# A change to a kernel

A Trainium2 kernel in raw Bass. Each change is traced through the code before it is run; then its result is given, and at the end why.

## The inputs

From the reference program:

~~~python
kernel_name = 'mk_seq_postln_d1_jaxref_r4_9fe9e4'
~~~

The reference program's inputs, by name, type and shape:

~~~text
L0_attn_X: float32 [8, 512, 256]
L0_attn_Wq: float32 [512, 256]
L0_attn_Wk: float32 [512, 256]
L0_attn_Wv: float32 [512, 256]
L0_attn_Wo: float32 [256, 512]
L0_attn_lq1: float32 [16, 16]
L0_attn_lk1: float32 [16, 16]
L0_attn_lq2: float32 [16, 16]
L0_attn_lk2: float32 [16, 16]
L0_attn_rms_scale: float32 [32]
L0_ffn_norm_gamma: float32 [256]
L0_ffn_slot_norm_gamma: float32 [256]
L0_ffn_slot_embeds: float32 [8, 128, 256]
L0_ffn_w1: float32 [8, 256, 1024]
L0_ffn_b1: float32 [8, 1024]
L0_ffn_w2: float32 [8, 1024, 256]
L0_ffn_b2: float32 [8, 256]
~~~

## The kernel

This version passes the check below. Parts that the changes do not touch are left out, as marked.

~~~python
import numpy as np
import concourse.bass as bass
from concourse import mybir
from contextlib import ExitStack
F32 = mybir.dt.float32
F32R = mybir.dt.float32r
ALU = mybir.AluOpType
ACT = mybir.ActivationFunctionType
AX = mybir.AxisListType
DBG = None
NB, N, D = 8, 512, 256
H, DH, DV = 16, 16, 32
E, S, HID = 8, 128, 1024
M = E * S
HD = H * DV
P = 128
NT, DC, HG = N // P, D // P, HD // P
STEPS = 2 * HG
HC = HID // P
# ... lines 20 to 30 stand in the diff
    assert not any(queues.values()), queues
    return out
def phase1_schedules():
# ... lines 34 to 46 stand in the diff
            "p": values(s - 1), "B": exponentials(s), "a": score(s + 2) if s + 2 < STEPS else [],
            "T": [("T", s + 1, 0)], "S": [("SQ", s // 2 - 1, 0)] if s and s % 2 == 0 else []})
# ... lines 49 to 68 stand in the diff
    return "act" if unit[0] == "SL" or unit[1] % 2 == 0 else "dve"
def read_by(units, reader, who, upto):
# ... lines 71 to 75 left out
A_PIECES = []
# ... lines 77 to 82 stand in the diff
        def sem(name):
            return ctx.enter_context(nc.semaphore(name))
# ... lines 85 to 88 left out
        def keep(name, shape, dt=F32):
            tensor, top[0] = place(name, shape, dt, top[0])
# ... lines 91 to 97 stand in the diff
        head_mean = keep("head_mean", [P, DV])
        head_rows = keep("head_rows", [P, P])
        neg_lam = keep("neg_lam", [P, HG])
        w_qk = [keep(f"w_qk{hl}", [P, 2, DC, HD], F32R) for hl in range(2)]
        w_v = [keep(f"w_v{hl}", [P, DC, HD], F32R) for hl in range(2)]
        w_o = [keep(f"w_o{hl}", [P, HG, D], F32R) for hl in range(2)]
        sn_t = [keep(f"sn_t{hl}", [P, DC, M], F32R) for hl in range(2)]
        gamma = keep("gamma", [P, D])
        q_stack = keep("q_stack", [P, H, N], F32R)
        k_stack = keep("k_stack", [P, H, N], F32R)
        v_sb = keep("v_sb", [P, NT, HD])
        xn_t = [keep(f"xn_t{hl}", [P, DC, N], F32R) for hl in range(2)]
        x_raw = keep("x_raw", [P, DC, N])
        x_res = keep("x_res", [P, NT, D])
        m_col = keep("m_col", [P, STEPS, 16])
# ... lines 113 to 119 stand in the diff
        at = p_at
        x_t, stage, on, disp, e_c, xn = [], [], [], [], [], []
# ... lines 122 to 142 left out
        o_sq, a2 = place("o_sq", [P, HG, N], F32, a2)
# ... lines 144 to 148 left out
        ed_t, a3 = place("ed_t", [P, 4, N], F32, a3)
        assert max(a2, a3) <= nc.sbuf_usable_end, (max(a2, a3), nc.sbuf_usable_end)
        raw_at = p_at
        w_qk_raw, raw_at = place("w_qk_raw", [P, 2, DC, HD], F32, raw_at)
        w_v_raw, raw_at = place("w_v_raw", [P, DC, HD], F32, raw_at)
        w_o_raw, raw_at = place("w_o_raw", [P, HG, D], F32, raw_at)
        slot_raw, raw_at = place("slot_raw", [P, E, D], F32, raw_at)
        slot_n, raw_at = place("slot_n", [P, E, D], F32, raw_at)
        slot_gamma, raw_at = place("slot_gamma", [P, D], F32, raw_at)
        rms_col, raw_at = place("rms_col", [P, 1], F32, raw_at)
        lam_in, raw_at = place("lam_in", [P, 4, HG, DH], F32, raw_at)
# ... lines 160 to 166 stand in the diff
        sl_scr = nc.dram_tensor("sl_scr", [E, DC, P, NB, S], F32, **({"kind": DBG} if DBG else {})).ap()
        eo_scr = nc.dram_tensor("eo_scr", [NB, S, E, D], F32, **({"kind": DBG} if DBG else {})).ap()
# ... lines 169 to 190 stand in the diff
                n = [0]
                def link(ins):
# ... lines 193 to 204 stand in the diff
                lo_part(v, w_v[1][:], w_v_raw[:], w_v[0][:])
                link(v.tensor_scalar(w_o_raw[:], w_o_raw[:], rms_col[:, 0:1], 1.0 - LAMBDA_INIT,
# ... lines 207 to 252 stand in the diff
                for k, (c, g) in enumerate(SN_UNITS):
# ... lines 254 to 272 left out
        def ahead(i):
            return isinstance(i, int)
        def w_seq(i, kind, a, b=0):
            return (W_FIRST if ahead(i) else W_UNITS).index((kind, a, b))
        def s_seq(kind, a, b=0):
            return S_UNITS.index((kind, a, b))
# ... lines 279 to 296 stand in the diff
            return w_by(i, n, "dve", w_dve, W_DVE)
# ... lines 298 to 308 stand in the diff
            return u_act, i * U_ACT + read_by(U_UNITS, u_reader, "act", n) + START
        def u_free(i, n):
# ... lines 311 to 319 stand in the diff
            def _(pe):
                mm = nc.tensor.matmul
                def products(out, pairs):
                    for k, (stationary, moving) in enumerate(pairs):
                        last = mm(out, stationary, moving, start=k == 0, stop=k == len(pairs) - 1)
                    return last
                def turn(i, schedule):
                    for kind, a, b in schedule:
# ... lines 328 to 359 left out
                        elif kind == "T":
# ... lines 361 to 364 left out
                            nc.tensor.transpose(w_unit(i, n)[0:16, 0:P], m_col[:, a, :], ident[:])\
                                .then_inc(w_ready, 1)
                        elif kind == "B":
                            if b == 0:
                                pe.wait_ge(m_row_in[a % 2], 64 * i + 16 * (a // 2 + 1))
# ... lines 370 to 388 stand in the diff
                                unit, col = p_piece(h, b)
                                q0 = P * b
# ... lines 391 to 397 left out
                        elif kind == "MS":
                            n = w_seq(i, kind, a)
# ... lines 400 to 413 stand in the diff
                        elif kind == "WO":
# ... lines 415 to 425 left out
                        elif kind == "XNT":
# ... lines 427 to 433 left out
                            last.then_inc(w_ready, 1)
                        elif kind == "L2":
                            n = s_seq(kind, a)
# ... lines 437 to 456 stand in the diff
                                pe.wait_ge(*w_free(i, n))
                            pe.wait_ge(ed_ready, i * E + a + 1)
# ... lines 459 to 476 left out
            def _(sp):
                def turn(i, schedule):
                    for kind, a, b in schedule:
# ... lines 480 to 488 left out
                        elif kind == "QK":
                            sp.wait_ge(*w_by_dve(i, w_seq(i, kind, a) + 1))
                            qk, hg, pos = a // HG, a % HG, QK_ORDER.index(a)
                            sp.dma_start(qk_scr[qk, :, P * hg:P * hg + P, :].rearrange("l p n -> p l n"),
                                         stage[pos % 3][:].bitcast(F32)).then_inc(stage_out[pos % 3], 16)
                            if pos in (1, 7):
# ... lines 495 to 502 stand in the diff
                                    view = qk_scr[q].rearrange("l (h m r) n -> l m r h n", m=2, r=DH)
# ... lines 504 to 521 left out
                        elif kind == "SL":
                            sp.wait_ge(*u_by_act(i, u_seq(kind, a, b) + 1))
                            sp.nop(nofuse=True)
                            sp.dma_start(
# ... lines 526 to 532 stand in the diff
                                         e_c[a % 2][:]).then_inc(ec_out[a % 2], 16)
# ... lines 534 to 550 left out
            def _(act):
                ac = nc.scalar.activation
                def turn(i, schedule):
                    for kind, a, b in schedule:
# ... lines 555 to 566 left out
                        elif kind == "T":
                            act.wait_ge(*w_made(i, n))
                            ac(m_row[:, a % 2, :], w_unit(i, n)[0:16, 0:P], ACT.Copy).then_inc(w_act, 1)
                        elif kind == "B":
                            n = s_seq(kind, a, b)
# ... lines 572 to 579 stand in the diff
                                act.wait_ge(o_squared, i * HG + a // 2 + START)
                            act.wait_ge(u_ready, i * NU + n + 1)
                            ac(o_tmp[:, 0 if kind == "PVS" else 1, :], u_bank(n), ACT.Copy)\
                                .then_inc(u_act, 1)
                        elif kind == "SQ":
                            act.wait_ge(o_ready, i * HG + a + 1)
                            ac(o_sq[:, a, :], o_sq[:, a, :], ACT.Square, scale=EPS ** 0.5)
# ... lines 587 to 616 stand in the diff
                                    act.wait_ge(stage_out[k], 16 * (i + 2) * STAGE_USES[k])
                            act.wait_ge(*w_made(i, n))
                            ac(disp[0][:, :, P * a:P * a + P], w_unit(i, n).rearrange("p (k m) -> p k m", m=P),
                               ACT.Copy).then_inc(td_hi, 1)
                        elif kind == "SL":
                            n = u_seq(kind, a, b)
                            if a:
# ... lines 624 to 631 stand in the diff
            @block.gpsimd
            def _(pool):
                g = nc.gpsimd
                def turn(i, schedule):
                    for kind, a, b in schedule:
# ... lines 637 to 653 stand in the diff
                                .then_inc(o_squared, 1)
# ... lines 655 to 665 left out
                pool.sem_inc(o_squared, START)
                turn(-1, FIRST)
                with pool.Fori(0, NB) as i:
                    turn(i, TURN)
# ... lines 670 to 676 stand in the diff
                        n_links[0] += 1
                        ins.then_inc(chain_d, 1)
                        dve.wait_ge(chain_d, i * LINKS + n_links[0])
                    for kind, a, b in schedule:
# ... lines 681 to 711 left out
                        elif kind == "PVV" and a % 2 and b == NT - 1:
# ... lines 713 to 715 left out
                            v.scalar_tensor_tensor(o_tmp[:, 0, :], u_bank(n), neg_lam[:, hg:hg + 1],
                                                   o_tmp[:, 0, :], ALU.mult, ALU.mult).then_inc(u_dve, 1)
                            dve.wait_ge(*u_by_dve(i, n + 1))
                            v.tensor_tensor(o_sb[:, hg, :], o_tmp[:, 0, :], o_tmp[:, 1, :], ALU.add)\
# ... lines 720 to 727 stand in the diff
                                .then_inc(w_dve, 1)
                            dve.wait_ge(*w_by_dve(i, n + 1))
                            link(v.tensor_copy(on[0][:, a, :], o_sb[:, a, :]))
                            lo_part(v, on[1][:, a, :], o_sb[:, a, :], on[0][:, a, :]).then_inc(on_ready, 1)
# ... lines 732 to 769 left out
                        elif kind == "LN":
                            dve.wait_ge(xn_ready, 2 * i + 1)
                            link(v.tensor_copy(xn[0][:], xn_f[:]))
                            lo_part(v, xn[1][:], xn_f[:], xn[0][:]).then_inc(xn_ready, 1)
                        elif kind == "XNT":
# ... lines 775 to 800 stand in the diff
                        elif kind == "TD":
                            hi, lo = (disp[hl][:, :, P * a:P * a + P] for hl in range(2))
                            dve.wait_ge(td_hi, i * E + a + 1)
# ... lines 804 to 843 left out
        PAIR_ORDER = []
        for k in range(2):
# ... lines 846 to 854 stand in the diff
        raws = [(w1_raw, w1_p), (sl_raw, sl_p), (w2_raw, w2_p)]
# ... lines 856 to 896 left out
                def products(out, pairs):
                    for q, (stationary, moving) in enumerate(pairs):
                        last = mm(out, stationary, moving, start=q == 0, stop=q == len(pairs) - 1)
                    return last
# ... lines 901 to 1003 left out
        ec_loaded = [sem(f"ec_loaded{k}") for k in range(2)]
        eo_loaded = [sem(f"eo_loaded{k}") for k in range(2)]
# ... lines 1006 to 1014 stand in the diff
            with fori(0, NB // 2 - 1) as i:
# ... lines 1016 to 1019 left out
        with nc.Block() as block:
# ... lines 1021 to 1089 left out
            def _(act):
                def work(batch, k, pair, order):
# ... lines 1092 to 1097 stand in the diff
                            act.wait_ge(te_ready, E * b + u + 1)
# ... lines 1099 to 1145 left out
        return np.repeat(x.reshape(HG, 4, DH).transpose(1, 0, 2), DV, axis=0)
# ... lines 1147 to 1150 left out
        "w_qk": np.stack([tiled(L0_attn_Wq.T), tiled(L0_attn_Wk.T)], axis=1),
        "w_v": tiled(L0_attn_Wv.T), "w_o": tiled(L0_attn_Wo.T),
        "lam_in": np.stack([per_head(x) for x in (L0_attn_lq1, L0_attn_lq2, L0_attn_lk1, L0_attn_lk2)], 1),
        "rms_col": np.tile(L0_attn_rms_scale, 4)[:, None],
# ... lines 1155 to 1162 left out
        "head_rows": np.tile(np.kron(np.eye(4), np.eye(DV // 4, 1) @ np.ones((1, DV))), (HG, 1))
# ... lines 1164 to 1178 left out
~~~

## The check

Each version is built for the chip and then run in the instruction-level simulator with its race detector on. The run must end, and the outputs must be finite and agree with the reference within bounds. A version can fail by a data race, a semaphore race, a deadlock, NaN or inf, wrong values, a read of memory that it has not written, or a refusal by the build. The simulator fills memory that was never written with NaN and refuses most reads of bytes that still belong to an earlier tile.

## Change 1, to the kernel above

~~~diff
--- before.py
+++ after.py
@@ -20,11 +20,14 @@
 LAMBDA_INIT = 0.8
 EPS = 1e-5
 NEG = -1e30
+S_START = 3
 START = 1
 PARTS = ((0, 0), (0, 1), (1, 0))
-STEP_ORDER = "aBaBaapaBBTapBaSapapaapppp"
-LAST_ORDER = "pppppppBpXqqBqBBBppppppppqSqmqmqqmmmvmwwnvfffnfvfnxxf21v2DD2DD2fffDfsfDff1sf1DfffDfffffsfff1sfffff"
+STEP_ORDER = "aBBBBaapaaBBBBTapBBaSapapaapppp"
+LAST_ORDER = ("ppppppppXBqBBqBBBBqBBBppppppppqSqqmqmmqmmvwwnvfffnfvxxfnf22v"
+              "fr2rD1frD2frD2cfrDsf12rDftc2rDfs12rDffDfscf1fsffcffff")
 QK_ORDER = [k for hg in range(HG) for k in (hg, HG + hg)]
+B_UNITS = 10
 def woven(order, queues):
     queues = {letter: list(units) for letter, units in queues.items()}
     out = [queues[letter].pop(0) for letter in order if queues[letter]]
@@ -34,13 +37,13 @@
     def score(s):
         return [("A", s, u) for u in range(10)]
     def exponentials(s):
-        return [("B", s, u) for u in range(5)]
+        return [("B", s, u) for u in range(B_UNITS)]
     def values(s):
         return [(kind, s, j) for kind in ("PVS", "PVV") for j in range(NT)] if s >= 0 else []
     def units(kind, count):
         return [(kind, k, 0) for k in range(count)]
     x_split, projections, v_units = [("XS", 0, 0)], [("QK", k, 0) for k in QK_ORDER], units("VP", NT)
-    first = [("XL", 0, 0)] + x_split + projections + v_units + score(0) + score(1) + [("T", 0, 0)]
+    first = [("XL", 0, 0)] + x_split + projections + v_units + score(0) + [("T", 0, 0)] + score(1)
     turn = [("XL", 0, 0)]
     for s in range(STEPS - 1):
         turn += woven(STEP_ORDER, {
@@ -49,20 +52,22 @@
     last = STEPS - 1
     turn += woven(LAST_ORDER, {
         "p": values(last - 1) + values(last), "B": exponentials(last), "S": [("SQ", HG - 1, 0)],
-        "X": x_split, "q": projections, "v": v_units, "f": score(0) + score(1),
-        "m": units("MS", 2) + units("MB", HG), "n": units("LN", 3), "w": units("WO", 2),
-        "x": units("XNT", DC), "2": units("L2", 4), "1": units("L1", NT), "D": units("TD", E),
+        "X": x_split, "t": [("T", 0, 0)], "q": projections, "v": v_units, "f": score(0) + score(1),
+        "m": units("MS", 1) + units("MB", HG), "n": units("LN", 3), "w": units("WO", 2),
+        "x": units("XNT", DC), "2": units("L2", E), "r": units("DN", E), "1": units("L1", NT),
+        "c": units("CN", NT), "D": units("TD", E),
         "s": [("SL", a, b) for a in range(2) for b in range(DC)]})
-    return first, turn + [("T", 0, 0)]
+    return first, turn
 FIRST, TURN = phase1_schedules()
 W_READER = {"QK": "dve", "VP": "act", "A": "dve", "T": "act", "MS": "act", "MB": "dve",
             "WO": "dve", "XNT": "dve", "TD": "dve"}
 W_FIRST, W_UNITS = ([x for x in units if x[0] in W_READER] for units in (FIRST, TURN))
-S_UNITS = [x for x in TURN if x[0] in ("B", "L2", "L1")]
+S_UNITS = [(kind, a, b + half) for kind, a, b in TURN if kind in ("B", "L2", "L1")
+           for half in range(2 if kind == "L1" else 1)]
 U_UNITS = [x for x in TURN if x[0] == "SL" or (x[0] in ("PVS", "PVV") and x[2] == NT - 1)]
 NW, NS, NU = len(W_UNITS), len(S_UNITS), len(U_UNITS)
-assert NW % 2 == 0 and NS % 2 == 0 and NU % 2 == 0
-assert W_FIRST[-2:] == W_UNITS[-2:]
+assert NW % 3 == 0 and NS % 3 == 0 and NU % 2 == 0
+assert W_FIRST[-3:] == W_UNITS[-3:]
 def w_reader(unit):
     return W_READER[unit[0]]
 def u_reader(unit):
@@ -77,6 +82,10 @@
 for _a in range(4):
     A_PIECES += [[(_a, 3, 0)], [(_a, 2, 0), (_a, 0, 384)]]
 A_PIECES += [[(0, 1, 0), (1, 1, 256)], [(2, 1, 0), (3, 1, 256)]]
+def b_pieces(u):
+    if u < 8:
+        return [(u // 2, 0, 0)] if u % 2 else [(u // 2, 1, 0), (u // 2, 3, 384)]
+    return [(2 * (u - 8) + k, 2, 256 * k) for k in range(2)]
 def layer(nc, t, out, stop_after=3):
     ctx = ExitStack()
     with ctx:
@@ -91,7 +100,6 @@
             return tensor
         ident = keep("ident", [P, P])
         powers = keep("powers", [P, 8])
-        eps_col = keep("eps_col", [P, 1])
         base = top[0]
         ones = keep("ones", [P, DV])
         mask_a = keep("mask_a", [P, N])
@@ -113,7 +121,7 @@
         m_row = keep("m_row", [16, 2, P], F32R)
         stat = keep("stat", [P, NT, 6])
         aggr = keep("aggr", [P, NT, 2])
-        small = keep("small", [P, 64])
+        small = keep("small", [P, 80])
         sumsq = keep("sumsq", [P, NT])
         p_at = top[0]
         p_sb = [keep(f"p_sb{k}", [P, 5, 1024]) for k in range(2)]
@@ -160,7 +168,6 @@
         lam_sum, raw_at = place("lam_sum", [P, 2, HG], F32, raw_at)
         assert raw_at <= nc.sbuf_usable_end
         psum = ctx.enter_context(nc.psum_tensor("psum", [P, 8, 512], F32))
-        W, SR, U = psum[:, 0:2, :], psum[:, 2:6, :], psum[:, 6:8, :]
         qk_scr = nc.dram_tensor("qk_scr", [2, 2, HD, N], F32, **({"kind": DBG} if DBG else {})).ap()
         x_scr = nc.dram_tensor("x_scr", [NB, P, NT, D], F32, **({"kind": DBG} if DBG else {})).ap()
         ec_scr = nc.dram_tensor("ec_scr", [NB, NT, P, M], F32, **({"kind": DBG} if DBG else {})).ap()
@@ -169,22 +176,26 @@
         start_scr = nc.dram_tensor("start_scr", [2, 16, 16], F32).ap()
         def lo_part(eng, lo, src, hi):
             return eng.tensor_tensor(lo, src, hi.bitcast(F32), ALU.subtract)
-        const_in, pro_dve, pro_pool, pro_act, pro_pe = (
-            sem(x) for x in ("const_in", "pro_dve", "pro_pool", "pro_act", "pro_pe"))
-        loads = [(ident, t["ident"]), (mask_a, t["mask_a"]), (head_mean, t["head_mean"]), (head_rows, t["head_rows"]), (gamma, t["gamma"]),
-                 (w_qk_raw, t["w_qk"]), (w_v_raw, t["w_v"]), (w_o_raw, t["w_o"]), (slot_raw, t["slot"]),
-                 (slot_gamma, t["slot_gamma"]), (rms_col, t["rms_col"]), (lam_in, t["lam_in"])]
+        slot_in, const_in, pro_dve, pro_pool, pro_const, pro_act, pro_pe = (
+            sem(x) for x in ("slot_in", "const_in", "pro_dve", "pro_pool", "pro_const", "pro_act", "pro_pe"))
+        slot_loads = [(slot_raw, t["slot"]), (slot_gamma, t["slot_gamma"]), (ident, t["ident"])]
+        const_loads = [(w_qk_raw, t["w_qk"]), (w_v_raw, t["w_v"]), (lam_in, t["lam_in"]),
+                       (w_o_raw, t["w_o"]), (rms_col, t["rms_col"]), (mask_a, t["mask_a"]),
+                       (head_mean, t["head_mean"]), (head_rows, t["head_rows"]), (gamma, t["gamma"])]
         SN_UNITS = [(c, g) for c in range(DC) for g in range(2)]
         def sn_bank(n):
             return psum[:, n, :]
-        slot_ready, squares_ready = 13, 10
+        squares_ready, slot_ready, dots_ready = 1, 4, 6
         with nc.Block() as block:
             @block.sync
             def _(sp):
-                for dst, src in loads:
+                for dst, src in slot_loads:
+                    sp.dma_start(dst[:], src).then_inc(slot_in, 16)
+                for dst, src in const_loads:
                     sp.dma_start(dst[:], src).then_inc(const_in, 16)
-                sp.wait_ge(pro_dve, 2)
-                sp.wait_ge(const_in, 16 * len(loads))
+                sp.wait_ge(pro_pool, 3)
+                sp.wait_ge(slot_in, 16 * len(slot_loads))
+                sp.wait_ge(const_in, 16 * len(const_loads))
             @block.vector
             def _(dve):
                 v = nc.vector
@@ -193,12 +204,27 @@
                     n[0] += 1
                     ins.then_inc(pro_dve, 1)
                     dve.wait_ge(pro_dve, n[0])
-                link(v.memset(k_stack[:].bitcast(F32), -1.0))
-                link(v.memset(q_stack[:].bitcast(F32), 0.0))
                 v.memset(ones[:], 1.0)
-                dve.wait_ge(const_in, 16 * len(loads))
+                dve.wait_ge(slot_in, 16 * len(slot_loads))
+                for e in range(E):
+                    ins = v.tensor_tensor_reduce(
+                        out=slot_n[:, e], in0=slot_raw[:, e], in1=slot_raw[:, e], scale=1.0, scalar=0.0,
+                        op0=ALU.mult, op1=ALU.add, accum_out=small[:, e:e + 1])
+                link(ins)
+                assert n[0] == squares_ready
+                dve.wait_ge(pro_pool, 1)
+                link(v.tensor_scalar(small[:, 8:16], small[:, 8:16], 1e-12, float(D) ** -0.5,
+                                     ALU.max, ALU.mult))
+                link(v.reciprocal(small[:, 16:24], small[:, 8:16]))
+                for e in range(E):
+                    ins = v.scalar_tensor_tensor(slot_n[:, e], slot_raw[:, e], small[:, 16 + e:17 + e],
+                                                 slot_gamma[:], ALU.mult, ALU.mult)
+                link(ins)
+                assert n[0] == slot_ready
+                dve.wait_ge(const_in, 16 * len(const_loads))
                 link(v.tensor_tensor(lam_in[:, 0:2], lam_in[:, 0:2], lam_in[:, 2:4], ALU.mult))
                 link(v.reduce_sum(lam_sum[:], lam_in[:, 0:2], AX.X))
+                assert n[0] == dots_ready
                 v.tensor_copy(w_qk[0][:], w_qk_raw[:])
                 link(v.tensor_copy(w_v[0][:], w_v_raw[:]))
                 lo_part(v, w_qk[1][:], w_qk_raw[:], w_qk[0][:])
@@ -207,46 +233,33 @@
                                      ALU.mult, ALU.mult))
                 link(v.tensor_copy(w_o[0][:], w_o_raw[:]))
                 lo_part(v, w_o[1][:], w_o_raw[:], w_o[0][:])
-                dve.wait_ge(pro_act, 1)
+                for k, (c, g) in enumerate(SN_UNITS):
+                    dve.wait_ge(pro_act, 1 + k)
+                    lo_part(v, sn_t[1][:, c, 512 * g:512 * g + 512], sn_bank(k),
+                            sn_t[0][:, c, 512 * g:512 * g + 512])
+                dve.wait_ge(pro_act, len(SN_UNITS) + 1)
                 link(v.tensor_tensor(neg_lam[:], lam_sum[:, 1, :], lam_sum[:, 0, :], ALU.subtract))
                 link(v.tensor_scalar(neg_lam[:], neg_lam[:], -LAMBDA_INIT, None, ALU.add))
-                for e in range(E):
-                    ins = v.tensor_tensor_reduce(
-                        out=slot_n[:, e], in0=slot_raw[:, e], in1=slot_raw[:, e], scale=1.0, scalar=0.0,
-                        op0=ALU.mult, op1=ALU.add, accum_out=small[:, e:e + 1])
-                link(ins)
-                assert n[0] == squares_ready
-                dve.wait_ge(pro_pool, 2)
-                link(v.tensor_scalar(small[:, 8:16], small[:, 8:16], 1e-12, float(D) ** -0.5,
-                                     ALU.max, ALU.mult))
-                link(v.reciprocal(small[:, 16:24], small[:, 8:16]))
-                for e in range(E):
-                    ins = v.scalar_tensor_tensor(slot_n[:, e], slot_raw[:, e], small[:, 16 + e:17 + e],
-                                                 slot_gamma[:], ALU.mult, ALU.mult)
-                link(ins)
-                assert n[0] == slot_ready
-                for k, (c, g) in enumerate(SN_UNITS):
-                    dve.wait_ge(pro_act, 2 + k)
-                    lo_part(v, sn_t[1][:, c, 512 * g:512 * g + 512], sn_bank(k),
-                            sn_t[0][:, c, 512 * g:512 * g + 512])
             @block.gpsimd
             def _(pool):
-                nc.gpsimd.memset(eps_col[:], EPS)
-                nc.gpsimd.memset(powers[:, 0:4], -0.5)
-                nc.gpsimd.memset(powers[:, 4:8], 0.5)
-                nc.gpsimd.memset(small[:, 40:48], 0.5).then_inc(pro_pool, 1)
-                pool.wait_ge(pro_pool, 1)
+                g = nc.gpsimd
+                g.memset(powers[:, 0:4], -0.5)
+                g.memset(powers[:, 4:8], 0.5)
+                g.memset(small[:, 40:48], 0.5).then_inc(pro_const, 1)
+                pool.wait_ge(pro_const, 1)
                 pool.wait_ge(pro_dve, squares_ready)
-                nc.gpsimd.tensor_tensor(small[:, 8:16], small[:, 0:8], small[:, 40:48], ALU.pow)\
+                g.tensor_tensor(small[:, 8:16], small[:, 0:8], small[:, 40:48], ALU.pow)\
                     .then_inc(pro_pool, 1)
+                g.memset(q_stack[:].bitcast(F32), 0.0).then_inc(pro_pool, 1)
+                g.memset(k_stack[:].bitcast(F32), -1.0).then_inc(pro_pool, 1)
             @block.scalar
             def _(act):
-                act.wait_ge(pro_dve, 4)
-                nc.scalar.activation(lam_sum[:], lam_sum[:], ACT.Exp).then_inc(pro_act, 1)
                 for k, (c, g) in enumerate(SN_UNITS):
                     act.wait_ge(pro_pe, k + 1)
                     nc.scalar.activation(sn_t[0][:, c, 512 * g:512 * g + 512], sn_bank(k), ACT.Copy)\
                         .then_inc(pro_act, 1)
+                act.wait_ge(pro_dve, dots_ready)
+                nc.scalar.activation(lam_sum[:], lam_sum[:], ACT.Exp).then_inc(pro_act, 1)
             @block.tensor
             def _(pe):
                 pe.wait_ge(pro_dve, slot_ready)
@@ -279,18 +292,22 @@
         def u_seq(kind, a, b=NT - 1):
             return U_UNITS.index((kind, a, b))
         def w_bank(n):
-            return W[:, n % 2, :]
+            return psum[:, n % 2, :]
         def w_unit(i, n):
-            return w_bank(n if ahead(i) else n + len(W_FIRST))
+            return psum[:, (n if ahead(i) else n + len(W_FIRST)) % 3, :]
+        def s_bank(n):
+            return psum[:, 3 + n % 3, :]
         def s_unit(n):
-            return SR[:, 2 * (n % 2):2 * (n % 2) + 2, :]
+            return psum[:, 2 + 2 * (n % 2):4 + 2 * (n % 2), :]
         def u_bank(n):
-            return U[:, n % 2, :]
+            return psum[:, 6 + n % 2, :]
         def w_made(i, n):
             return w_ready, n + 1 if ahead(i) else len(W_FIRST) + i * NW + n + 1
         def w_by(i, n, who, done, per_turn):
             if ahead(i):
                 return done, read_by(W_FIRST, w_reader, who, n)
+            if n < 0:
+                i, n = i - 1, NW + n
             return done, (read_by(W_FIRST, w_reader, who, len(W_FIRST)) + i * per_turn
                           + read_by(W_UNITS, w_reader, who, n))
         def w_by_dve(i, n):
@@ -298,11 +315,11 @@
         def w_by_act(i, n):
             return w_by(i, n, "act", w_act, W_ACT)
         def w_reused(i, n):
-            return n >= 2 or not ahead(i)
+            return n >= 3 or not ahead(i)
         def w_free(i, n):
-            before = (W_FIRST if ahead(i) else W_UNITS)[n - 2]
+            before = (W_FIRST if ahead(i) else W_UNITS)[n - 3]
             by = w_by_dve if w_reader(before) == "dve" else w_by_act
-            return by(i, max(n - 1, 0))
+            return by(i, n - 2)
         def u_by_dve(i, n):
             return u_dve, i * U_DVE + read_by(U_UNITS, u_reader, "dve", n) + START
         def u_by_act(i, n):
@@ -311,9 +328,9 @@
             by = u_by_dve if u_reader(U_UNITS[n - 2]) == "dve" else u_by_act
             return by(i, max(n - 1, 0))
         def s_by_act(i, n):
-            return s_done, i * NS + n + START
+            return s_done, i * NS + n + S_START
         def s_free(i, n):
-            return s_by_act(i, max(n - 1, 0))
+            return s_by_act(i, n - 2)
         r_rms = o_tmp[:, 0, :]
         with nc.Block() as block:
             @block.tensor
@@ -370,19 +387,16 @@
                             n = s_seq(kind, a, b)
                             pe.wait_ge(*s_free(i, n))
                             r, hg = 64 * (a % 2), a // 2
-                            unit = s_unit(n)
-                            pieces = ([(b, 1, 0, 0), (b, 3, 0, 384), (b, 0, 1, 0)] if b < 4 else
-                                      [(h, 2, h // 2, 256 * (h % 2)) for h in range(4)])
-                            for h, j, bank, col in pieces:
+                            for h, j, col in b_pieces(b):
                                 q0 = P * j
-                                last = mm(unit[:, bank, col:col + N - q0],
+                                last = mm(s_bank(n)[:, col:col + N - q0],
                                           k_stack[r:r + 50, 4 * hg + h, q0:q0 + P],
                                           q_stack[r:r + 50, 4 * hg + h, q0:N], start=True, stop=True)
                             last.then_inc(s_ready, 1)
                         elif kind in ("PVS", "PVV"):
                             n = u_seq(kind, a, NT - 1)
                             if b == 0:
-                                pe.wait_ge(masked, i * 5 * STEPS + 5 * (a + 1))
+                                pe.wait_ge(masked, i * B_UNITS * STEPS + B_UNITS * (a + 1))
                                 pe.wait_ge(*u_free(i, n))
                             hg = a // 2
                             for h in range(4):
@@ -400,14 +414,13 @@
                             pe.wait_ge(*w_free(i, n))
                             pe.wait_ge(o_squared, i * HG + HG + START)
                             for hg in range(HG):
-                                last = mm(w_unit(i, n)[DV * hg:DV * hg + DV, 0:N // 2], head_mean[:],
-                                          o_sq[:, hg, N // 2 * a:N // 2 * a + N // 2],
-                                          start=True, stop=True, skip_group_check=True)
+                                last = mm(w_unit(i, n)[DV * hg:DV * hg + DV, :], head_mean[:],
+                                          o_sq[:, hg, :], start=True, stop=True, skip_group_check=True)
                             last.then_inc(w_ready, 1)
                         elif kind == "MB":
                             n = w_seq(i, kind, a)
                             pe.wait_ge(*w_free(i, n))
-                            pe.wait_ge(r_ready, 2 * i + 2)
+                            pe.wait_ge(r_ready, i + 1)
                             rows = slice(DV * a, DV * a + DV)
                             mm(w_unit(i, n), head_rows[rows, :], r_rms[rows, :], start=True, stop=True)\
                                 .then_inc(w_ready, 1)
@@ -437,20 +450,16 @@
                             pe.wait_ge(*s_free(i, n))
                             if a == 0:
                                 pe.wait_ge(*w_by_dve(i, w_seq(i, "XNT", 1) + 1))
+                            products(s_bank(n), [
+                                (sn_t[x][:, c, P * a:P * a + P], xn_t[y][:, c, :])
+                                for c in range(DC) for x, y in PARTS]).then_inc(s_ready, 1)
+                        elif kind == "L1":
                             for k in range(2):
-                                mt = 2 * a + k
-                                last = products(s_unit(n)[:, k, :], [
-                                    (sn_t[x][:, c, P * mt:P * mt + P], xn_t[y][:, c, :])
-                                    for c in range(DC) for x, y in PARTS])
-                            last.then_inc(s_ready, 1)
-                        elif kind == "L1":
-                            n = s_seq(kind, a)
-                            pe.wait_ge(*s_free(i, n))
-                            for k in range(2):
-                                last = products(s_unit(n)[:, k, :], [
+                                n = s_seq(kind, a, k)
+                                pe.wait_ge(*s_free(i, n))
+                                products(s_bank(n), [
                                     (xn_t[x][:, c, P * a:P * a + P], sn_t[y][:, c, 512 * k:512 * k + 512])
-                                    for c in range(DC) for x, y in PARTS])
-                            last.then_inc(s_ready, 1)
+                                    for c in range(DC) for x, y in PARTS]).then_inc(s_ready, 1)
                         elif kind == "TD":
                             n = w_seq(i, kind, a)
                             if w_reused(i, n):
@@ -495,8 +504,9 @@
                                 for k in range(min(3, pos + 1)):
                                     sp.wait_ge(stage_out[k], 16 * ((i + 1) * STAGE_USES[k]
                                                                    + len(range(k, pos + 1, 3))))
+                                    sp.nop(nofuse=True)
                                 if not ahead(i):
-                                    sp.wait_ge(s_ready, i * NS + s_seq("B", 1 if pos == 1 else 7, 4) + 1)
+                                    sp.wait_ge(s_ready, i * NS + s_seq("B", 1 if pos == 1 else 7, B_UNITS - 1) + 1)
                                     sp.nop(nofuse=True)
                                 loaded, g0, g1 = (stack_first, 0, 1) if pos == 1 else (stack_rest, 1, HG)
                                 for q in range(2):
@@ -526,7 +536,7 @@
                                 sl_scr[4 * a:4 * a + 4, b, :, bass.ds(i, 1), :]
                                 .rearrange("e p o s -> p (e o) s"),
                                 slots[:, b, :].rearrange("p (e s) -> p e s", e=4)).then_inc(slots_out[b], 16)
-                        elif kind == "L1":
+                        elif kind == "CN":
                             sp.wait_ge(ec_ready, i * NT + a + 1)
                             sp.nop(nofuse=True)
                             sp.dma_start(ec_scr[bass.ds(i, 1), a].rearrange("o p m -> (o p) m"),
@@ -572,8 +582,8 @@
                             if b == 0 and a >= 2:
                                 act.wait_ge(u_ready, i * NU + 2 * (a - 1))
                             act.wait_ge(s_ready, i * NS + n + 1)
-                            ac(p_sb[a % 2][:, b, :], s_unit(n).rearrange("p k n -> p (k n)"), ACT.Exp,
-                               scale=float(DH) ** -0.5).then_inc(s_done, 1)
+                            ac(p_sb[a % 2][:, b // 2, 512 * (b % 2):512 * (b % 2) + 512], s_bank(n),
+                               ACT.Exp, scale=float(DH) ** -0.5).then_inc(s_done, 1)
                         elif kind in ("PVS", "PVV") and a % 2 == 0 and b == NT - 1:
                             n = u_seq(kind, a)
                             if kind == "PVS":
@@ -587,30 +597,25 @@
                             ac(o_tmp[:, 1, :], o_sb[:, a, :], ACT.Square).then_inc(squares, 1)
                         elif kind == "MS":
                             act.wait_ge(*w_made(i, n))
-                            ac(r_rms[:, N // 2 * a:N // 2 * a + N // 2], w_unit(i, n)[:, 0:N // 2],
-                               ACT.Sqrt).then_inc(w_act, 1)
+                            ac(r_rms, w_unit(i, n), ACT.Sqrt).then_inc(w_act, 1)
                         elif kind == "XNT":
                             act.wait_ge(*w_made(i, n))
                             ac(xn_t[0][:, a, :], w_unit(i, n), ACT.Copy).then_inc(xnt_hi, 1)
                         elif kind == "L2":
                             n = s_seq(kind, a)
-                            act.wait_ge(gneg_ready, i * 4 + a + 1)
-                            for k in range(2):
-                                mt = 2 * a + k
-                                if mt >= 4:
-                                    act.wait_ge(w_ready, i * NW + w_seq(i, "TD", mt - 4) + 1)
-                                last = ac(ed_t[:, mt % 4, :], s_unit(n)[:, k, :], ACT.Exp,
-                                          bias=small[:, 16 + mt:17 + mt],
-                                          accum_out=small[:, 24 + mt:25 + mt])
-                            last.then_inc(s_done, 1)
+                            if a >= 4:
+                                act.wait_ge(*w_made(i, w_seq(i, "TD", a - 4)))
+                            act.wait_ge(gneg_ready, i * E + a + 1)
+                            ac(ed_t[:, a % 4, :], s_bank(n), ACT.Exp, bias=small[:, 16 + a:17 + a],
+                               accum_out=small[:, 24 + a:25 + a]).then_inc(s_done, 1)
                         elif kind == "L1":
-                            n = s_seq(kind, a)
-                            act.wait_ge(cneg_ready, i * NT + a + 1)
                             if a >= 2:
                                 act.wait_ge(ec_out[a % 2], 32 * i + 16)
-                            ac(e_c[a % 2][:], s_unit(n).rearrange("p k n -> p (k n)"), ACT.Exp,
-                               bias=small[:, 44 + a:45 + a],
-                               accum_out=small[:, 48 + a:49 + a]).then_inc(s_done, 1)
+                            act.wait_ge(cneg_ready, i * NT + a + 1)
+                            for k in range(2):
+                                ac(e_c[a % 2][:, 512 * k:512 * k + 512], s_bank(s_seq(kind, a, k)), ACT.Exp,
+                                   bias=small[:, 44 + a:45 + a],
+                                   accum_out=small[:, 68 + 2 * a + k:69 + 2 * a + k]).then_inc(s_done, 1)
                         elif kind == "TD":
                             if a == 0:
                                 for k in range(3):
@@ -624,8 +629,8 @@
                                 act.wait_ge(slots_out[b], 32 * i + 16)
                             act.wait_ge(u_ready, i * NU + n + 1)
                             ac(slots[:, b, :], u_bank(n), ACT.Copy).then_inc(u_act, 1)
-                for x in (s_done, u_act):
-                    act.sem_inc(x, START)
+                act.sem_inc(s_done, S_START)
+                act.sem_inc(u_act, START)
                 turn(-1, FIRST)
                 with act.Fori(0, NB) as i:
                     turn(i, TURN)
@@ -637,17 +642,13 @@
                         if kind == "B":
                             pool.wait_ge(*s_by_act(i, s_seq(kind, a, b) + 1))
                             pool.nop(nofuse=True)
-                            unit = p_sb[a % 2][:, b, :]
-                            if b < 4:
-                                tiles = [unit[:, 0:P].rearrange("p (k n) -> p k n", n=P),
-                                         unit[:, 384:384 + 2 * P].rearrange("p (k n) -> p k n", n=P)]
-                            else:
-                                tiles = [unit.rearrange("p (k n) -> p k n", k=4)[:, :, 0:P]]
-                            for x in tiles:
-                                last = g.affine_select(out=x, in_=x, compare_op=ALU.is_ge, fill=0.0, base=0,
-                                                       pattern=[[0, x.shape[1]], [1, P]],
-                                                       channel_multiplier=-1)
-                            last.then_inc(masked, 1)
+                            unit = p_sb[a % 2][:, b // 2, 512 * (b % 2):512 * (b % 2) + 512]
+                            firsts = [col // P for _, _, col in b_pieces(b)]
+                            tiles = unit.rearrange("p (k n) -> p k n", n=P)[
+                                :, 0::(firsts[-1] or NT), :]
+                            g.affine_select(out=tiles, in_=tiles, compare_op=ALU.is_ge, fill=0.0, base=0,
+                                            pattern=[[0, tiles.shape[1]], [1, P]],
+                                            channel_multiplier=-1).then_inc(masked, 1)
                         elif kind == "SQ":
                             pool.wait_ge(squares, i * HG + a + 1)
                             g.tensor_tensor(o_sq[:, a, :], o_sq[:, a, :], o_tmp[:, 1, :], ALU.add)\
@@ -670,7 +671,7 @@
             @block.vector
             def _(dve):
                 v = nc.vector
-                LINKS = 24
+                LINKS = 28
                 def turn(i, schedule):
                     n_links = [0]
                     def link(ins):
@@ -720,8 +721,7 @@
                                 .then_inc(o_ready, 1)
                         elif kind == "MS":
                             dve.wait_ge(*w_by_act(i, n + 1))
-                            half = r_rms[:, N // 2 * a:N // 2 * a + N // 2]
-                            v.reciprocal(half, half).then_inc(r_ready, 1)
+                            v.reciprocal(r_rms, r_rms).then_inc(r_ready, 1)
                         elif kind == "MB":
                             dve.wait_ge(*w_made(i, n))
                             v.tensor_tensor(o_sb[:, a, :], o_sb[:, a, :], w_unit(i, n), ALU.mult)\
@@ -775,26 +775,25 @@
                             dve.wait_ge(xnt_hi, 2 * i + a + 1)
                             lo_part(v, xn_t[1][:, a, :], w_unit(i, n), xn_t[0][:, a, :]).then_inc(w_dve, 1)
                         elif kind == "L2":
-                            n = s_seq(kind, a)
-                            dve.wait_ge(s_ready, i * NS + n + 1)
-                            link(v.reduce_max(small[:, 8 + 2 * a:10 + 2 * a], s_unit(n), AX.X))
-                            v.tensor_scalar(small[:, 16 + 2 * a:18 + 2 * a], small[:, 8 + 2 * a:10 + 2 * a],
-                                            -1.0, None, ALU.mult).then_inc(gneg_ready, 1)
-                            dve.wait_ge(*s_by_act(i, n + 1))
-                            link(v.reciprocal(small[:, 32 + 2 * a:34 + 2 * a],
-                                              small[:, 24 + 2 * a:26 + 2 * a]))
-                            for mt in (2 * a, 2 * a + 1):
-                                v.tensor_scalar(ed_t[:, mt % 4, :], ed_t[:, mt % 4, :],
-                                                small[:, 32 + mt:33 + mt], None, ALU.mult)\
-                                    .then_inc(ed_ready, 1)
+                            dve.wait_ge(s_ready, i * NS + s_seq(kind, a) + 1)
+                            v.reduce_max(small[:, 16 + a:17 + a], s_bank(s_seq(kind, a)), AX.X,
+                                         negate=True).then_inc(gneg_ready, 1)
+                        elif kind == "DN":
+                            dve.wait_ge(*s_by_act(i, s_seq("L2", a) + 1))
+                            link(v.reciprocal(small[:, 32 + a:33 + a], small[:, 24 + a:25 + a]))
+                            v.tensor_scalar(ed_t[:, a % 4, :], ed_t[:, a % 4, :], small[:, 32 + a:33 + a],
+                                            None, ALU.mult).then_inc(ed_ready, 1)
                         elif kind == "L1":
-                            n = s_seq(kind, a)
-                            dve.wait_ge(s_ready, i * NS + n + 1)
-                            link(v.reduce_max(small[:, 40 + a:41 + a],
-                                              s_unit(n).rearrange("p k n -> p (k n)"), AX.X))
-                            v.tensor_scalar(small[:, 44 + a:45 + a], small[:, 40 + a:41 + a],
-                                            -1.0, None, ALU.mult).then_inc(cneg_ready, 1)
-                            dve.wait_ge(*s_by_act(i, n + 1))
+                            for k in range(2):
+                                n, col = s_seq(kind, a, k), 60 + 2 * a + k
+                                dve.wait_ge(s_ready, i * NS + n + 1)
+                                last = v.reduce_max(small[:, col:col + 1], s_bank(n), AX.X)
+                            link(last)
+                            v.reduce_max(small[:, 44 + a:45 + a], small[:, 60 + 2 * a:62 + 2 * a], AX.X,
+                                         negate=True).then_inc(cneg_ready, 1)
+                        elif kind == "CN":
+                            dve.wait_ge(*s_by_act(i, s_seq("L1", a, 1) + 1))
+                            link(v.reduce_sum(small[:, 48 + a:49 + a], small[:, 68 + 2 * a:70 + 2 * a], AX.X))
                             link(v.reciprocal(small[:, 52 + a:53 + a], small[:, 48 + a:49 + a]))
                             v.tensor_scalar(e_c[a % 2][:], e_c[a % 2][:], small[:, 52 + a:53 + a], None,
                                             ALU.mult).then_inc(ec_ready, 1)
@@ -846,9 +845,10 @@
             for hf in range(2):
                 for u in range(4):
                     PAIR_ORDER.append(("H", k, hf, u))
-                    if (hf, u) in ((0, 1), (0, 3), (1, 1)):
-                        PAIR_ORDER.append(("SPLIT", k, 0, 2 * hf + u // 2))
-            PAIR_ORDER += [("EO", k, hf, u) for hf in range(2) for u in range(2)]
+                    if (hf, u) in ((0, 1), (0, 3)):
+                        PAIR_ORDER.append(("SPLIT", k, 0, u // 2))
+            PAIR_ORDER += [("EO", k, 0, 0), ("EO", k, 0, 1), ("SPLIT", k, 0, 2),
+                           ("EO", k, 1, 0), ("EO", k, 1, 1)]
         H_UNITS = [x for x in PAIR_ORDER if x[0] == "H"]
         EO_UNITS = [x for x in PAIR_ORDER if x[0] == "EO"]
         NH, NE = len(H_UNITS), len(EO_UNITS)
@@ -1006,9 +1006,8 @@
         x_loaded = [sem(f"x_loaded{k}") for k in range(2)]
         out_stored = [sem(f"out_stored{k}") for k in range(2)]
         PREPARE3 = [("ES", 0, 0)] + [("TE", 0, u) for u in range(E)]
-        ORDER3 = [("ES", 1, 0)]
-        for u in range(NT):
-            ORDER3 += [("Y", 0, u), ("TE", 1, 2 * u), ("TE", 1, 2 * u + 1)]
+        ORDER3 = woven("YTTYETTYTTYTT", {"Y": [("Y", 0, u) for u in range(NT)], "E": [("ES", 1, 0)],
+                                         "T": [("TE", 1, u) for u in range(E)]})
         ORDER3 += [("LN", 0, 0)]
         def batches(fori, work):
             work(-1, 1, -1, [(kind, 1, u) for kind, _, u in PREPARE3])
@@ -1092,6 +1091,8 @@
                     for kind, ahead_by, u in order:
                         b, kb, pb = batch + 1, 1 - k, pair + k
                         if kind == "ES":
+                            if order is ORDER3:
+                                act.wait_ge(y_ready, NT * batch + 1)
                             act.wait_ge(eo_loaded[kb], 16 * pb + 16)
                             nc.scalar.activation(eo_p[kb][0][:], eo_in[kb][:], ACT.Copy).then_inc(eo_hi, 1)
                         elif kind == "TE":
~~~

### Trace

1. Hunks in order.
- Constants: `S_START = 3`, new `STEP_ORDER` and `LAST_ORDER`, `B_UNITS = 10`.
- Schedules: ten B units per step, FIRST runs T(0) before score(1), and DN, CN and `t` are new. L1 counts as two S units. The W and S moduli become 3.
- `b_pieces` is new. `eps_col` and the `W, SR, U` views go. `small` becomes 80 wide.
- Prologue: loads split over `slot_in` and `const_in`, stack memsets on Pool, slots handled first, Exp last.
- PSUM: W uses banks 0-2, S 3-5, U 6-7. The free waits look three units back.
- B, PV, MS, MB, L2, L1, DN, CN and the Pool mask are rewritten. `LINKS` is 28.
- `PAIR_ORDER` moves SPLIT 2. `ORDER3` moves ES and adds a `y_ready` wait.

2. Does `woven` leave units over? `STEP_ORDER` has 11 a (10 needed), 10 B, 8 p, one T and one S. `LAST_ORDER` has p 16, B 10, q 8, m 5, v 4, w 2, n 3, x 2, `2` 8, r 8, D 8, `1` 4, c 4, s 4, one each of t, X and S, and f 24 for 20 units. Excess letters are skipped, so the assert holds.

3. Modulus asserts. W per turn: QK 8, VP 4, A 80, T 8, MS 1, MB 4, WO 2, XNT 2, TD 8 = 117 = 3·39. S: 80 + 8 + 8 = 96. U: 16 + 4 = 20. W_FIRST is 8+4+20+1 = 33, so `(n + 33) % 3` continues the rotation. After the last D five f remain, so both lists end in A(1,7..9). The assert closes.

4. `w_free`. For n=0 the predecessor is W_UNITS[-3], and `by(i, -2)` becomes turn i-1 with upto NW-2, which includes index NW-3. For n=1 it covers NW-2. For n=2 it is `by(i, 0)`, all of the earlier turn. At i=0 the sum gives the FIRST count less the last two, all read by DVE in both lists, so W_FIRST[-3] is covered. The final value is positive. A FIRST unit with n=3 waits for unit 0.

5. `s_free`: `i*NS + n - 2 + 3`. Unit n-3 done means s_done = 3 + i·96 + (n-3) + 1, the same number. For i=0, n=0 it asks 1, which S_START covers. L1 with k=1 asks for a unit before k=0, so it never waits on itself.

6. B pieces. Even u: j=1 (384 wide) at 0 and j=3 (128) at 384. Odd u: j=0, 512 wide. u=8,9: two 256 pieces. They land at `b // 2` and `512 * (b % 2)`, where the old layout put them. The mask slices start at blocks {0,3}, {0} and {0,2}, the same diagonal tiles. `masked` is 10 per step, matching the PV wait. Two `start=True` groups share a bank, but neither accumulates afterwards; the Trainium skill's PSUM page says only bits are cleared, not data.

7. Does overwriting `p_sb` come too early? All eight values(6) precede X and the first q, so buffer 0 is out of use. Buffer 1 is finished by the second eight p before m. B with a>=2 still waits `i * NU + 2 * (a - 1)`. SP reloads the first stack after B(1,9), the rest after B(7,9), both earlier in PE order.

8. T(0) now comes after 12 f, so all A(0) precede it. A(1) reads partitions from 64 while step 0 uses the half from 0. `m_row_in[0]`: B(6) waited 64i+64 before PE reaches T(0), so increments do not mix. The source wait inside T is left out.

9. L2/DN/TD order: 2,2,v,f,r0,2(2),r1,D0,1(0),f,r2,D1,2(3),f,r3,D2,2(4),c0. ACT L2(4) waits TD0, already in PE order, before reusing `ed_t[0]`; L2(7) needs TD3, earlier again. DN(a) precedes TD(a) each time. First s follows D3, third s follows D7. No cycle appears. DVE's read of an S bank ends before ACT's, by `gneg_ready` or `cneg_ready`, so DVE and ACT do not collide in a bank; PE returns only after s_done.

10. L1/CN: ACT L1(2) waits `ec_out[0] >= 32i+16`. CN(0) and CN(1) come earlier, so it can be met. Accumulator columns are 68..75, inside 80; the max columns 60..67 are read after `link(last)`. ACT's next write of 68.. follows `cneg_ready`, hence the earlier CN. Whether left-out LN lines use 60..63 is unseen. Which wait guards the end-of-turn `e_c` stores from the next turn is also left out; B(1) still follows T(1) and XL as before.

11. LINKS: the old L2 gave 8 and L1 8. Now DN gives 8, L1 4, CN 8: 20 against 16. 24+4 = 28 agrees.

12. MS: one 512-column matmul per head group, in four separate quadrants of one bank. ACT takes Sqrt, DVE the reciprocal, and `r_ready` rises once per turn, so MB's `i + 1` is right. `o_squared` orders the last users of `o_tmp` before r_rms is written.

13. SQ(0) sits in step 2 before PVV(1,3). ACT blocks there, but PE's remaining units are A and p, read by DVE, so PE reaches PVV. Not a deadlock.

14. Prologue. Links: squares 1, scale 2, reciprocal 3, slots 4, lambda 5 and 6; the asserts hold. Pool's pow is pro_pool's first increment, DVE waits 1, the memsets make 3 and SP waits 3. ACT makes 4 copies and then Exp: `1 + k` and 5 match. `ident` is in slot_loads, waited for before DVE's count 4, which PE waits on. Pool's 0.5 columns are ordered by `pro_const`.

15. Removed names: `eps_col`, `W`, `SR`, `U`. No printed line still reads them; `s_unit` and `w_bank` keep their old banks for later phases. Unseen lines are not judged. `small` grows 64 bytes; the space total cannot be formed.

16. PAIR_ORDER keeps three SPLITs per k, the third later but before the next k. In ORDER3, `YTTYETTYTTYTT` has 4 Y, 8 T and 1 E. Two TE now precede ES. Could TE read ES output? In PREPARE3 ES came first, but ES fills `eo_p` from `eo_in` on `eo_loaded`, whereas TE has its own `te_ready`; its source lines are unseen. There is a separate `ec_loaded` input, and eight units match the 1024 columns of ec. The new wait needs Y(0), earlier in the same order.

17. Weighing: counts, banks and waits all close. The riskiest new access is PE's reuse of an S bank three units on, closed by `return s_by_act(i, n - 2)` with `S_START`. What remains is left-out lines (e_c storage, SPLIT, LN columns) and the negative-n wait. The forecast is that the check is passed.

Verdict before the run: it passes the check (chance of passing: 77 in 100).

### Result

The version passed the check.

## Why change 1 passed

A near version deadlocked:

~~~text
DeadlockException: Deadlock detected!
simulate(): machine quiescent with 15 timeline(s) still parked — deadlock:
  Core 0: PE waits for DVE, DVE waits for ACT, ACT waits for PE.
  The program has branches, so an instruction said to be still to come may never run.
  Core 0: PE is stuck at I-1903 (Matmult, kernel.py:463): ed_ready (Sem133) is 6 and must be >= 7. DVE I-4221 (TensorScalarPtr, kernel.py:778) adds 1 on each pass of its loop, and DVE is stuck in that loop at I-4358; 7 more instructions would add to it.
[cut]
~~~

From that version to this one (the hunks that bear on the fault; 9 others are left out):

~~~diff
--- before.py
+++ after.py
@@ -25,5 +25,6 @@
 PARTS = ((0, 0), (0, 1), (1, 0))
 STEP_ORDER = "aBBBBaapaaBBBBTapBBaSapapaapppp"
-LAST_ORDER = "ppppppppXBqBBqBBBBqBBBppppppppqSqqmqmmqmmvwwnvfffnfvxxfnf2f22vr2rD1fDr2rDfc2fDrDfsf1frDffDc2frDfDsff1f2rDfffffsfcf1sffffcff"
+LAST_ORDER = ("ppppppppXBqBBqBBBBqBBBppppppppqSqqmqmmqmmvwwnvfffnfvxxfnf22v"
+              "fr2rD1frD2frD2cfrDsf12rDftc2rDfs12rDffDfscf1fsffcffff")
 QK_ORDER = [k for hg in range(HG) for k in (hg, HG + hg)]
 B_UNITS = 10
~~~

The order string is what could most easily have broken. PE's TD(a) waits `pe.wait_ge(ed_ready, i * E + a + 1)`. Only DN(a) raises `ed_ready`, after ACT's exponential of L2(a), which needs PE's L2(a) matmuls. Since every engine walks the same woven list, L2(a) and DN(a) must precede TD(a).

In the passing `LAST_ORDER` they do. L2(5), DN(5), TD(4) stand in `12rD`; L2(6), DN(6), TD(5) in `tc2rD`; L2(7), DN(7), TD(6) in the second `12rD`; TD(7) follows.

The near string has `f1frDffDc2frD`: DN(5), TD(5), then TD(6), and only afterwards CN(1), L2(6), DN(6). PE waits at TD(6) for `ed_ready` 7 in the first pass, while its own L2(6) lies behind that wait. The message shows the same: "is 6 and must be >= 7". DVE is likely at its TD(6) wait on `td_hi`, and ACT at `act.wait_ge(*w_made(i, n))` for the same unit, which gives the three-engine cycle. The message does not name those two waits.

The rule comes from the code: a wait can never be met if its only producer depends on later work of the waiting queue. The other differing lines do not enter this cycle.

The trace in hindsight. The forecast was right. Step 9 decided it: it unrolled the order and stated "DN(a) precedes TD(a) each time", the property the near version breaks. It printed the list only up to c0, but the remainder recounts as claimed.

The counts hold: 117 W units, 96 S, 20 U, 33 in W_FIRST, five A units after the last TD, links 20 against 16.

Step 8 rested on unseen A lines for the partition half. Steps 10 and 16 left the LN columns, the `e_c` overlap and TE's sources open. The pass settles these doubts for the simulator only; a chip run is not run.

To carry over. When a hand-written order string interleaves pipeline stages on several in-order engines, number each letter's occurrences and check for every index that the producing units (here `2`, then `r`) stand before the consuming `D`. Matching letter totals do not show this.
